# A change to a kernel

A Trainium2 kernel in raw Bass. Each change is traced through the code before it is run; then its result is given, and at the end why.

## The inputs

The reference program's inputs, by name, type and shape:

~~~text
x: float32 [128, 128, 128]
adj: float32 [128, 128, 128]
L0_gnn_W1: float32 [5, 128, 256]
L0_gnn_b1: float32 [5, 256]
L0_gnn_W2: float32 [5, 256, 128]
L0_gnn_b2: float32 [5, 128]
L0_gnn_fusion_w: float32 [5]
L0_ffn_Wr: float32 [128, 8]
L0_ffn_br: float32 [8]
L0_ffn_ln_g: float32 [8, 128]
L0_ffn_ln_b: float32 [8, 128]
L0_ffn_W1: float32 [8, 128, 512]
L0_ffn_b1: float32 [8, 512]
L0_ffn_W2: float32 [8, 512, 128]
L0_ffn_b2: float32 [8, 128]
~~~

## The kernel

This version passes the check below. Parts that the changes do not touch are left out, as marked.

~~~python
from contextlib import ExitStack
import concourse.bass as bass
import numpy as np
from concourse import mybir
ALU = mybir.AluOpType
ACT = mybir.ActivationFunctionType
AX_X = mybir.AxisListType.X
F32 = mybir.dt.float32
F16 = mybir.dt.float16
BF16 = mybir.dt.bfloat16
I32 = mybir.dt.int32
B = N = D = 128
GROUPS = [[(0, 25)], [(0, 9)], [(0, 1), (9, 6)], [(6, 3), (12, 3)], [(3, 3), (9, 3)]]
SIZE = [sum(c for _, c in r) for r in GROUPS]
# ... lines 15 to 23 left out
E, H = 8, 512
HC = H // 128
PAIRS = E * (E - 1) // 2
CH = 32
CHUNKS = [32, 64, 96, 0]
GRP = CH // 4
MEAN, NBIAS, RSTD, WA, WB, TOKEN = 0, 128, 129, 130, 131, 132
ROW = 133
# ... lines 32 to 39 stand in the diff
S4096 = S64 * S64
NOWHERE = 1 << 20
NEG = -1e30
def build(nc, x, adj, gW1, gb1, gW2, gb2, fusion, Wr, br, ln_g, ln_b, W1, b1, W2, b2, out):
    with ExitStack() as ctx:
        def sb(name, shape, dt=F32):
            return ctx.enter_context(nc.sbuf_tensor(name, shape, dt))
        def sem(name):
            return ctx.enter_context(nc.semaphore(name))
# ... lines 49 to 51 left out
        pay_dram = nc.dram_tensor("pay_rows", [(DUMMY + 1) * 128, ROW], F32).ap()
        out_rows = out.rearrange("b n d -> (b n) d")
        bank = [ctx.enter_context(nc.psum_tensor(f"bank{i}", [128, 512], F32)) for i in range(8)]
        pay = sb("pay", [128, N, ROW])
        slot = sb("slot", [128, N], I32)
# ... lines 57 to 76 left out
        wr = sb("wr", [128, E])
        brb = sb("brb", [128, E])
        rev = sb("rev", [128, E])
        logit = sb("logit", [128, CH, E])
# ... lines 81 to 87 left out
        pick = scratch[:, 0:CH * E].rearrange("p (n e) -> p n e", e=E)
        score = scratch[:, CH * E:2 * CH * E].rearrange("p (n e) -> p n e", e=E)
        inpair = scratch[0:PAIRS, 0:TABLE]
        ahead = scratch[0:PAIRS, TABLE:2 * TABLE]
# ... lines 92 to 94 left out
        ident = sb("ident", [128, 128])
        vrow = sb("vrow", [1, 3, PAIRS])
        one = sb("one", [1, 1])
        tri = sb("tri", [PAIRS, PAIRS])
        tline = sb("tline", [PAIRS, TABLE])
# ... lines 100 to 106 stand in the diff
        stage = sb("stage", [128, E * H * 2])
# ... lines 108 to 116 stand in the diff
        at0 += NG * NG
        acomp = split_w[:, at0:at0 + OFF2[5]]
        at0 += OFF2[5]
        nt_sb = split_w[:, at0:at0 + OFF2[5]]
# ... lines 121 to 132 stand in the diff
        def take(words, dt=F32):
            v = flat[:, at[0]:at[0] + words]
            at[0] += words
            return v if dt == F32 else v.bitcast(dt)
        prow = [take(ROW) for _ in range(RING)]
# ... lines 138 to 148 stand in the diff
        in_chunk = [sem(f"in_chunk{c}") for c in range(4)]
        in_router = sem("in_router")
        in_experts = sem("in_experts")
# ... lines 152 to 159 left out
        zeros = sem("zeros")
# ... lines 161 to 185 left out
        logits_taken = sem("logits_taken")
# ... lines 187 to 189 left out
        rank_ready = sem("rank_ready")
        rank_taken = sem("rank_taken")
        slots_ready = sem("slots_ready")
# ... lines 193 to 201 stand in the diff
        vcol_ready = sem("vcol_ready")
        member_ready = sem("member_ready")
        trow_ready = sem("trow_ready")
# ... lines 205 to 225 stand in the diff
            sp.dma_start(pay[:, 16:NG, 0:D], x[:, 16:NG, :]).then_inc(in_graph, 16)
            sp.dma_start(adjs[:, :].rearrange("p (i j) -> p i j", j=NG), adj[:, 0:NG, 0:NG]).then_inc(in_adj, 16)
# ... lines 228 to 230 left out
            sp.dma_start(brb[:, :], br.rearrange("(o e) -> o e", o=1).to_broadcast([128, E])).then_inc(in_router, 16)
            sp.dma_start(gw1[:, :, :], gW1.rearrange("g d h -> d g h")).then_inc(in_gw, 16)
            sp.dma_start(gw2[:, :, :, :], gW2.rearrange("g (c p) d -> p g c d", c=2)).then_inc(in_gw, 16)
            with nc.allow_non_contiguous_dma(reason="small bias columns"):
# ... lines 235 to 239 left out
            for g in range(5):
                to = 0
                for first, count in GROUPS[g]:
                    sp.dma_start(xg_dram[g][:, to * D:(to + count) * D],
                                 xn[:, first:first + count, :].rearrange("p i d -> p (i d)")).then_inc(xg_out, 16)
                    to += count
# ... lines 246 to 252 left out
            sp.dma_start(w1f, W1.rearrange("e d h -> d e h")).then_inc(in_experts, 16)
            for c in range(HC):
                sp.dma_start(w2f[:, :, c, :], W2[:, c * 128:(c + 1) * 128, :].rearrange("e p d -> p e d")).then_inc(in_experts, 16)
# ... lines 256 to 262 stand in the diff
                g, q = QUADS[i]
                p = ROWS[g]
# ... lines 265 to 282 left out
            sp.wait_ge(o_ready, NQ)
            for r in (0, 32):
# ... lines 285 to 292 stand in the diff
            sp.dma_start(pay_dram[DUMMY * 128:(DUMMY + 1) * 128, :], padding[:, :]).then_inc(pads_out, 16)
            sp.wait_ge(table_ready, 1)
            for p in range(PAIRS):
                r = sp.value_load(padint[0:1, p:p + 1], min_val=0, max_val=DUMMY * 128 - 128)
                sp.dma_start(pay_dram[bass.ds(r, 128), :], padding[:, :]).then_inc(pads_out, 16)
# ... lines 298 to 304 stand in the diff
                sp.dma_start(prow[s], pay_dram[bass.ds(r, 128), :]).then_inc(in_tile[s], 16)
            for t in range(RING):
                load_tile(t, t, None)
            with sp.Fori(1, TILES // RING) as i:
                for s in range(RING):
                    load_tile(i * RING + s, s, i)
            for t in range(TILES, TABLE):
                load_tile(t, t - TILES, TILES // RING)
            for s in range(RING):
                sp.wait_ge(out_tile[s], TILES // RING * 16)
        @block.gpsimd
        def _(pool):
            nc.gpsimd.memset(padding[:, :], 0.0).then_inc(zeros, 1)
            nc.gpsimd.memset(ones16[:, :], 1.0).then_inc(zeros, 1)
            nc.gpsimd.memset(ident[:, :], 0.0).then_inc(zeros, 1)
            nc.gpsimd.memset(below[:, :], 0.0).then_inc(zeros, 1)
            nc.gpsimd.memset(tri[:, :], 1.0).then_inc(zeros, 1)
            for g in range(4):
# ... lines 323 to 329 stand in the diff
            pool.wait_ge(zeros, 15)
            nc.gpsimd.memset(restart[:, :, 0:1], 0.0)
            nc.gpsimd.iota(padding[:, TOKEN:TOKEN + 1].bitcast(I32), pattern=[[0, 1]], base=NOWHERE, channel_multiplier=0)
            nc.gpsimd.affine_select(out=ident[:, :], in_=ident[:, :], compare_op=ALU.not_equal, fill=1.0, base=0,
# ... lines 334 to 338 left out
            for g in range(4):
                nc.gpsimd.affine_select(out=mask[g][:, :], in_=mask[g][:, :], compare_op=ALU.is_ge, fill=0.0,
                                        base=0, pattern=[[-SIZE[g], BATCHES[g]]], channel_multiplier=1).then_inc(zeros, 1)
            pool.wait_ge(zeros, 19)
# ... lines 343 to 345 left out
            nc.gpsimd.iota(pay[:, :, TOKEN:TOKEN + 1].bitcast(I32), pattern=[[1, N], [0, 1]], base=0, channel_multiplier=N)
            for dst, pattern, base, mult in (
                (rev[:, :], [[-1, E]], E, 0), (pairs[:, :], [[1, PAIRS]], 0, 0),
                (tline[:, :], [[1, TABLE]], 0, 0), (vrow[:, 2, :], [[REGION, PAIRS]], -2 * DUMMY, 0),
                (tadd[:, 2, :], [[1, TABLE]], 2 * DUMMY, 0), (padrow[:, 0, :], [[REGION * 128, PAIRS]], 0, 0),
            ):
                nc.gpsimd.iota(dst, pattern=pattern, base=base, channel_multiplier=mult,
                               allow_small_or_imprecise_dtypes=True)
            first = 0
            for a in range(E - 1):
                k = E - 1 - a
                nc.gpsimd.memset(vrow[:, 0, first:first + k], float(a))
                nc.gpsimd.iota(vrow[:, 1, first:first + k], pattern=[[1, k]], base=a + 1, channel_multiplier=0,
                               allow_small_or_imprecise_dtypes=True)
                first += k
            nc.gpsimd.memset(tadd[:, 0:2, :], 0.0).then_inc(consts, 1)
            for c in range(4):
                pool.wait_ge(slots_ready, c + 1)
                for n in range(CHUNKS[c], CHUNKS[c] + CH):
                    nc.gpsimd.indirect_dma_start(
# ... lines 366 to 390 stand in the diff
            def link(ins):
                own[0] += 1
                ins.then_inc(act_own, 1)
                act.wait_ge(act_own, own[0])
            act.wait_ge(consts, 1)
            act.wait_ge(var_ready, 1)
            nc.scalar.activation(ln[:, 1, 0:NG], ln[:, 0, 0:NG], ACT.Sqrt, bias=epsc[:, :]).then_inc(root_ready, 1)
            act.wait_ge(deg_ready, 1)
            nc.scalar.activation(deg[:, 3, :], deg[:, 2, :], ACT.Sqrt).then_inc(root_ready, 1)
            def root1(c):
                act.wait_ge(var_ready, 2 + 2 * c)
                nc.scalar.activation(ln[:, 1, :], ln[:, 0, :], ACT.Sqrt, bias=epsc[:, :]).then_inc(root_ready, 1)
            def root2(c):
                act.wait_ge(var_ready, 3 + 2 * c)
                nc.scalar.activation(ln[:, 4, :], ln[:, 3, :], ACT.Sqrt, bias=epsc[:, :]).then_inc(root_ready, 1)
            def normalise(c):
                act.wait_ge(ln_ready, c + 1)
                for j in range(GRP):
# ... lines 409 to 411 left out
                    for n in range(4):
                        m = 4 * j + n
                        last = nc.scalar.activation(y[:, k % 2, n, :], pay[:, CHUNKS[c] + m, 0:D], ACT.Identity,
                                                    bias=ln[:, 5, m:m + 1], scale=ln[:, 2, m:m + 1])
# ... lines 416 to 419 left out
            def take_yT(k):
# ... lines 421 to 423 left out
                nc.scalar.activation(yT[:, k % 2, :], bank[5 + k % 2][:, :], ACT.Copy).then_inc(yT_ready, 1)
# ... lines 425 to 432 left out
            nc.scalar.activation(fus[:, :], fus[:, :], ACT.Exp, bias=fstat[:, 0:1], accum_out=fstat[:, 1:2])\
                .then_inc(fexp_ready, 1)
            def quad(i):
# ... lines 436 to 440 left out
                for c in range(2):
                    last = nc.scalar.activation(hs[:, i % 2, c, 0:p4], bank[1 + c][:, 0:p4], ACT.Relu,
                                                bias=gb1s[:, g, c:c + 1])
# ... lines 444 to 446 left out
            def post(i):
                g, q = QUADS[i]
                p = ROWS[g]
                act.wait_ge(gpre_ready, i + 1)
# ... lines 451 to 460 stand in the diff
                        root2(c)
                    if i == first + 3:
# ... lines 463 to 503 stand in the diff
            pe.wait_ge(in_router, 32)
            def transposes(k):
# ... lines 506 to 510 left out
                for n in range(4):
                    last = nc.tensor.transpose(bank[5 + k % 2][:, n * 128:(n + 1) * 128], y[:, k % 2, n, :], ident[:, :])
                last.then_inc(yt_ready, 1)
            def logits(k):
                pe.wait_ge(yT_ready, k + 1)
                if k % GRP == 0 and k >= GRP:
                    pe.wait_ge(logits_taken, k // GRP)
                for n in range(4):
                    col = (4 * (k % GRP) + n) * E
                    last = nc.tensor.matmul(bank[7][:, col:col + E], yT[:, k % 2, n * 128:(n + 1) * 128], wr[:, :],
# ... lines 521 to 528 left out
            def ranks(c):
                pe.wait_ge(hot_ready, c + 1)
                half = PAIRS // 2
                for b in range(2):
                    s = slice(b * half, (b + 1) * half)
                    o = bank[5 + b][:, 0:half * CH].rearrange("p (a n) -> p a n", n=CH)
# ... lines 535 to 540 left out
            def z(i):
# ... lines 542 to 546 left out
                for k in range(4):
                    last = nc.tensor.matmul(bank[0][:, k * p:(k + 1) * p], xpack[0:p, i % 2, k, :], bd[0:p, i % 2, k, 0:p],
                                            start=True, stop=True)
                last.then_inc(z_ready, 1)
            def h(i):
# ... lines 552 to 556 left out
                for c in range(2):
                    last = nc.tensor.matmul(bank[1 + c][:, 0:p4], gw1[:, g, c * 128:(c + 1) * 128], zs[:, i % 2, 0:p4],
                                            start=True, stop=True)
                last.then_inc(h_ready, 1)
            def s_(i):
# ... lines 562 to 566 left out
                for k in range(4):
                    for c in range(2):
                        last = nc.tensor.matmul(bank[3][0:p, k * D:(k + 1) * D], hs[:, i % 2, c, k * p:(k + 1) * p],
                                                gw2[:, g, c, :], start=(c == 0), stop=(c == 1))
                last.then_inc(s_ready, 1)
            def o(i):
# ... lines 573 to 576 left out
                    pe.wait_ge(gpre_ready, i)
                for k in range(4):
# ... lines 579 to 584 stand in the diff
            z(0)
            for i in range(NQ):
                h(i)
                if i >= 1:
                    o(i - 1)
# ... lines 590 to 607 stand in the diff
            nc.tensor.matmul(bank[1][0:PAIRS, 0:1], seen[:, 4, :], ones16[:, 0:1], start=True, stop=True)
            nc.tensor.matmul(bank[2][0:1, 0:PAIRS], ones16[:, 0:1], seen[:, 4, :], start=True, stop=True).then_inc(cnt_ready, 1)
            pe.wait_ge(ntile_ready, 1)
            nc.tensor.matmul(bank[3][0:PAIRS, 0:1], tri[:, :], tcnt[:, 1:2], start=True, stop=True)
            for k in range(3):
                last = nc.tensor.matmul(bank[3][0:PAIRS, 1 + k:2 + k], vrow[:, k, :], one[:, :], start=True, stop=True)
            last.then_inc(tincl_ready, 1)
            pe.wait_ge(member_ready, 1)
            for k in range(3):
# ... lines 617 to 680 stand in the diff
            V = nc.vector
            def link(ins):
                own[0] += 1
# ... lines 684 to 689 stand in the diff
                link(last)
                me, mo, qe, qo = (stat[:, 0:count, k] for k in (1, 4, 2, 5))
                V.tensor_tensor(small[:, 0, 0:count], me, mo, ALU.subtract)
                V.tensor_tensor(small[:, 1, 0:count], me, mo, ALU.add)
                link(V.tensor_tensor(small[:, 2, 0:count], qe, qo, ALU.add))
                link(V.scalar_tensor_tensor(out=small[:, 3, 0:count], in0=small[:, 0, 0:count], scalar=D / 4.0,
                                            in1=small[:, 0, 0:count], op0=ALU.mult, op1=ALU.mult))
                link(V.tensor_tensor(small[:, 4, 0:count], small[:, 2, 0:count], small[:, 3, 0:count], ALU.add))
                V.tensor_scalar(ln[:, 0, 0:count], small[:, 4, 0:count], 1.0 / D, None, ALU.mult).then_inc(var_ready, 1)
# ... lines 699 to 702 left out
            link(V.scalar_tensor_tensor(out=ln[:, 5, 0:NG], in0=small[:, 1, 0:NG], scalar=-0.5, in1=ln[:, 2, 0:NG],
                                        op0=ALU.mult, op1=ALU.mult))
            for j in range(NG):
                last = V.tensor_scalar(xn[:, j, :], pay[:, j, 0:D], ln[:, 2, j:j + 1], ln[:, 5, j:j + 1],
                                       ALU.mult, ALU.add)
            last.then_inc(xn_done, 1)
            dve.wait_ge(in_adj, 16)
            link(V.tensor_scalar(adjs[:, 0:NG * NG:NG + 1], adjs[:, 0:NG * NG:NG + 1], 1.0, None, ALU.add))
# ... lines 711 to 726 left out
            V.tensor_tensor(deg[:, 2, :], deg[:, 0, :], deg[:, 1, :], ALU.add).then_inc(deg_ready, 1)
# ... lines 728 to 748 left out
            def norms2(c):
# ... lines 750 to 753 left out
                V.tensor_scalar(small[:, 3, :], small[:, 1, :], -0.5, None, ALU.mult).then_inc(var_ready, 1)
                link(V.scalar_tensor_tensor(out=ln[:, 5, :], in0=small[:, 1, :], scalar=-0.5, in1=ln[:, 2, :],
                                            op0=ALU.mult, op1=ALU.mult))
            def norms3(c):
# ... lines 758 to 762 left out
                V.tensor_tensor(row[:, :, NBIAS], small[:, 3, :], row[:, :, RSTD], ALU.mult).then_inc(ln_ready, 1)
            def over(v):
                return v.rearrange("p (n o) -> p n o", o=1).to_broadcast([128, CH, E])
            def route(c):
# ... lines 767 to 769 left out
                V.tensor_tensor(logit[:, :, :], bank[7][:, 0:CH * E].rearrange("p (n e) -> p n e", e=E), brbb, ALU.add)\
                    .then_inc(logits_taken, 1)
                dve.wait_ge(logits_taken, c + 1)
# ... lines 773 to 781 left out
                V.tensor_tensor(small[:, 5, :], small[:, 1, :], small[:, 0, :], ALU.subtract).then_inc(gap_ready, 1)
# ... lines 783 to 797 left out
                V.tensor_tensor(seen[:, c + 1, :], seen[:, c, :], running[:, :, CH - 1], ALU.add).then_inc(seen_ready, 1)
                V.tensor_scalar(small[:, 14, :], small[:, 13, :], float(REGION * 128), None, ALU.mult).then_inc(hot_ready, 1)
# ... lines 800 to 832 left out
            def blocks(i):
# ... lines 834 to 838 left out
                for k in range(4):
                    last = V.tensor_tensor(
                        bd[0:p, i % 2, k, 0:p].rearrange("p (b n) -> p b n", n=s),
                        npack[0:p, i % 2, k, 0:s].rearrange("p (o n) -> p o n", o=1).to_broadcast([p, n, s]),
                        mask[min(g, 3)][0:p, :].rearrange("p (b o) -> p b o", o=1).to_broadcast([p, n, s]), ALU.mult)
                last.then_inc(bd_ready, 1)
            def take_z(i):
# ... lines 846 to 849 left out
                V.tensor_copy(zs[:, i % 2, 0:p4], bank[0][:, 0:p4]).then_inc(zs_ready, 1)
            def take_s(i):
# ... lines 852 to 855 left out
                V.tensor_copy(ss[0:p, i % 2, :, :], bank[3][0:p, :].rearrange("p (k d) -> p k d", d=D)).then_inc(ss_ready, 1)
            def take_o(i):
# ... lines 858 to 862 left out
                V.scalar_tensor_tensor(
                    out=gpre[0:p, :, :], in0=bank[4][0:p, :].rearrange("p (k d) -> p k d", d=D),
# ... lines 865 to 878 stand in the diff
            for i in range(NQ):
                if i >= 1:
                    take_o(i - 1)
                    if i + 1 < NQ:
                        blocks(i + 1)
# ... lines 884 to 890 stand in the diff
                        norms2(c)
                    if i == first + 3:
                        norms3(c)
                    if i == first + 5:
# ... lines 895 to 909 stand in the diff
                col = OFF[g]
                for first, count in GROUPS[g]:
                    v = pay[:, first:first + count, 0:D]
                    last = V.tensor_tensor(v, v, gl[:, col:col + count, :], ALU.add)
                    col += count
                    if g < 4 or first != GROUPS[4][-1][0]:
# ... lines 916 to 923 left out
            V.tensor_tensor(padint[:, :], bank[2][0:1, 0:PAIRS], padrow[:, 0, :], ALU.add)
            link(V.tensor_scalar(tint[:, 0:1], bank[1][0:PAIRS, 0:1], 127.0, None, ALU.add))
# ... lines 926 to 928 left out
            link(V.tensor_copy(tcnt[:, 2:3], bank[3][0:PAIRS, 0:1]))
            link(V.tensor_tensor(tcnt[:, 3:4], tcnt[:, 2:3], tcnt[:, 1:2], ALU.subtract))
            V.tensor_copy(tcnt[:, 4:6], bank[3][0:PAIRS, 1:3])
            V.tensor_tensor(tcnt[:, 6:7], bank[3][0:PAIRS, 3:4], tcnt[:, 3:4], ALU.subtract)
            V.tensor_scalar(ahead[:, :], tline[:, :], tcnt[:, 3:4], None, ALU.is_ge)
            link(V.tensor_scalar(inpair[:, :], tline[:, :], tcnt[:, 2:3], None, ALU.is_ge))
            V.tensor_tensor(inpair[:, :], ahead[:, :], inpair[:, :], ALU.subtract).then_inc(member_ready, 1)
# ... lines 936 to 990 stand in the diff
    import numpy as _np
    import concourse.bacc as _bacc
# ... lines 993 to 1000 left out
    args.append(nc.dram_tensor("out_0", (B, N, D), _mybir.dt.float32, kind="ExternalOutput").ap())
# ... lines 1002 to 1004 left out
~~~

## The check

Each version is built for the chip and then run in the instruction-level simulator with its race detector on. The run must end, and the outputs must be finite and agree with the reference within bounds. A version can fail by a data race, a semaphore race, a deadlock, NaN or inf, wrong values, a read of memory that it has not written, or a refusal by the build. The simulator fills memory that was never written with NaN and refuses most reads of bytes that still belong to an earlier tile.

## Change 1, to the kernel above

~~~diff
--- before.py
+++ after.py
@@ -32,8 +32,12 @@
 REGION = B * N // 128 + 1
 DUMMY = PAIRS * REGION
 TILES = B * N // 128 + PAIRS
-RING = 6
+RING = 12
 AHEAD = 2
+BACK = 2
+UNITS = 2 * RING
+WRING = 8
+BLOCK = 4 * H + D
 TABLE = TILES + AHEAD
 EPS = 1e-5
 S64 = 64.0
@@ -100,7 +104,8 @@
         tcnt = sb("tcnt", [PAIRS, 8])
         tint = sb("tint", [PAIRS, 2], I32)
         tadd = sb("tadd", [1, 4, TABLE])
-        table = sb("table", [1, 3, TABLE], I32)
+        experts = sb("experts", [1, TABLE, 2], I32)
+        place_of = sb("place_of", [1, TABLE], I32)
         padrow = sb("padrow", [1, 2, PAIRS])
         padint = sb("padint", [1, PAIRS], I32)
         padding = sb("padding", [128, ROW])
@@ -108,9 +113,15 @@
         w1f = stage[:, 0:E * H].rearrange("p (e h) -> p e h", e=E)
         w2f = stage[:, E * H:2 * E * H].rearrange("p (e c d) -> p e c d", e=E, c=HC)
         gl = stage[:, 0:COLS * D].rearrange("p (i d) -> p i d", d=D)
-        split_w = sb("split_w", [128, 2 * E * H])
-        w1s = split_w[:, 0:E * H].bitcast(F16).rearrange("p (e t h) -> p e t h", e=E, t=2)
-        w2s = split_w[:, E * H:2 * E * H].bitcast(F16).rearrange("p (e t h) -> p e t h", e=E, t=2)
+        split_w = sb("split_w", [128, E * BLOCK // 2])
+        blocks_w = split_w[:, :].bitcast(F16).rearrange("p (e w) -> p e w", e=E)
+        w1s = blocks_w[:, :, 0:2 * H].rearrange("p e (t h) -> p e t h", t=2)
+        w2s = blocks_w[:, :, 2 * H:4 * H].rearrange("p e (c t d) -> p e c t d", c=HC, t=2)
+        b2s = blocks_w[:, :, 4 * H:BLOCK]
+        last_block = split_w[:, (E - 1) * BLOCK // 2:E * BLOCK // 2]
+        b1f = last_block[0:E, 0:H]
+        mix = last_block[:, H:H + 2 * D].rearrange("p (a m) -> p a m", a=2)
+        pick64 = last_block[0:E, H + 2 * D:H + 4 * D].rearrange("p (a m) -> p a m", a=2)
         xn = split_w[:, 0:NG * D].rearrange("p (i d) -> p i d", d=D)
         at0 = NG * D
         adjs = split_w[:, at0:at0 + NG * NG]
@@ -121,12 +132,10 @@
         lng = sb("lng", [128, E])
         lnb = sb("lnb", [128, E])
         g64 = sb("g64", [128, E])
-        b1s = sb("b1s", [128, E * HC])
-        b1t = sb("b1t", [128, E * HC])
-        b2s = sb("b2s", [128, E * D], F16)
         b2f = zs[0:33, :, :].rearrange("p a n -> p (a n)")
         b2hi = bd[0:33, 0, :, :].rearrange("p k n -> p (k n)").bitcast(F16)
         ones64 = sb("ones64", [128, 128], F16)
+        ident16 = sb("ident16", [128, 128], F16)
         epsc = sb("epsc", [128, 1])
         flat = pay[:, :, :].rearrange("p n r -> p (n r)")
         at = [0]
@@ -138,11 +147,13 @@
         orow = [take(D) for _ in range(RING)]
         at[0] += at[0] % 2
         xnt = [take(D) for _ in range(2)]
-        xh = [take(D // 2, F16) for _ in range(2)]
-        xl = [take(D // 2, F16) for _ in range(2)]
+        xsplit = [take(D, F16) for _ in range(2)]
+        xT = [take(D, F16) for _ in range(2)]
         hid = [take(H) for _ in range(4)]
         hh = [take(H // 2, F16) for _ in range(4)]
         hl = [take(H // 2, F16) for _ in range(4)]
+        wbuf = [take(BLOCK // 2, F16) for _ in range(WRING)]
+        assert at[0] <= N * ROW
         in_graph = sem("in_graph")
         in_adj = sem("in_adj")
         in_gw = sem("in_gw")
@@ -193,9 +204,10 @@
         rows_out = sem("rows_out")
         seen_ready = sem("seen_ready")
         w_high = sem("w_high")
-        w_done = sem("w_done")
-        b1_ready = sem("b1_ready")
         b2_done = sem("b2_done")
+        mix_ready = sem("mix_ready")
+        w1_ready = sem("w1_ready")
+        w_low = sem("w_low")
         cnt_ready = sem("cnt_ready")
         ntile_ready = sem("ntile_ready")
         tincl_ready = sem("tincl_ready")
@@ -205,21 +217,29 @@
         table_ready = sem("table_ready")
         in_tile = [sem(f"in_tile{i}") for i in range(RING)]
         out_tile = [sem(f"out_tile{i}") for i in range(RING)]
-        xn_ready = sem("xn_ready")
+        xin_own = sem("xin_own")
+        xin_ready = sem("xin_ready")
         xt_ready = sem("xt_ready")
-        xh_ready = sem("xh_ready")
-        xl_ready = sem("xl_ready")
+        xT_taken = sem("xT_taken")
+        w_copied = sem("w_copied")
         hid_ready = sem("hid_ready")
         gelu_ready = sem("gelu_ready")
-        hh_ready = sem("hh_ready")
+        high_ready = sem("high_ready")
         split_ready = sem("split_ready")
         e_ready = sem("e_ready")
         half_ready = sem("half_ready")
         row_ready = sem("row_ready")
         row_seen = sem("row_seen")
+        ident_ready = sem("ident_ready")
+        def load_values(ap, engine, max_val):
+            return nc.values_load_multi_w_load_instructions(
+                ap, engines=[engine], min_val=0, max_val=max_val,
+                skip_runtime_bounds_check_because="the table's entries are clamped when it is made")[1]
+        def load_one(ap, engine, max_val):
+            return load_values(ap, engine, max_val)[0]
         block = ctx.enter_context(nc.Block())
-        def node_view(t, first, count):
-            return t[:, first:first + count, 0:D]
+        def x_bank(s):
+            return bank[s % 2][:, 0:D].bitcast(F16)
         @block.sync
         def _(sp):
             sp.dma_start(pay[:, 0:16, 0:D], x[:, 0:16, :]).then_inc(in_graph, 16)
@@ -256,7 +276,7 @@
             with nc.allow_non_contiguous_dma(reason="small columns of scales and biases"):
                 sp.dma_start(lng[:, :], ln_g.rearrange("e d -> d e")).then_inc(in_experts, 16)
                 sp.dma_start(lnb[:, :], ln_b.rearrange("e d -> d e")).then_inc(in_experts, 16)
-                sp.dma_start(b1t[:, :], b1.rearrange("e (c p) -> p (e c)", c=HC)).then_inc(in_experts, 16)
+            sp.dma_start(b1f, b1).then_inc(in_experts, 16)
             sp.wait_ge(xg_out, 16 * sum(len(r) for r in GROUPS))
             sp.wait_ge(nt_out, 16 * 5)
             def load_pack(i):
@@ -285,8 +305,7 @@
                 sp.dma_start(b2f[r:r + 1, :], b2.rearrange("(o e) d -> o (e d)", o=1)).then_inc(in_b2, 16)
             for i in range(2):
                 sp.wait_ge(go_out[i], 16 * (NQ // 2))
-            sp.wait_ge(w_done, 1)
-            sp.wait_ge(b1_ready, 1)
+            sp.wait_ge(w_low, 2 * E)
             for g in range(5):
                 sp.dma_start(gl[:, OFF[g]:OFF[g + 1], :].rearrange("p i d -> p (i d)"), go_dram[g]).then_inc(in_gl, 16)
             sp.wait_ge(consts, 1)
@@ -298,7 +317,7 @@
             sp.wait_ge(pads_out, 16 * (PAIRS + 1))
             sp.wait_ge(rows_out, 16 * N)
             def load_tile(t, s, round_):
-                r = sp.value_load(table[0:1, 2, bass.ds(t, 1)], min_val=0, max_val=DUMMY)
+                r = load_one(place_of[0:1, bass.ds(t, 1)], mybir.EngineType.SP, DUMMY)
                 r = sp.snap(r * 128)
                 if round_ is not None:
                     sp.wait_ge(out_tile[s], round_ * 16)
@@ -323,7 +342,7 @@
                 nc.gpsimd.memset(mask[g][:, :], 1.0).then_inc(zeros, 1)
             nc.gpsimd.memset(epsc[:, :], EPS).then_inc(zeros, 1)
             nc.gpsimd.memset(ones64[:, :], S64).then_inc(zeros, 1)
-            nc.gpsimd.memset(b2s[:, :], 0.0).then_inc(zeros, 1)
+            nc.gpsimd.memset(pick64, 0.0).then_inc(zeros, 1)
             nc.gpsimd.memset(one[:, :], 1.0).then_inc(zeros, 1)
             nc.gpsimd.memset(seen[:, 0, :], 0.0).then_inc(zeros, 1)
             nc.gpsimd.memset(restart[:, :, :], 1.0).then_inc(zeros, 1)
@@ -366,25 +385,45 @@
                         out=pay_dram, out_offset=bass.IndirectOffsetOnAxis(ap=slot[:, n:n + 1], axis=0),
                         in_=pay[:, n, :], in_offset=None).then_inc(rows_out, 16)
             last_token = pool.to_reg(B * N - 1)
-            def scatter(t, s):
-                pool.wait_ge(row_ready, t + 1)
+            def prepare(t, s, i, n):
+                pool.wait_ge(in_tile[s % RING], 16 * (i + 1 + s // RING))
+                pool.sem_inc(row_seen, 1)
+                if n is not None:
+                    pool.wait_ge(xt_ready, n)
+                    pool.sem_inc(row_seen, 1)
+                nc.gpsimd.tensor_scalar(xnt[s % 2][:, 1:D], prow[s % RING][:, 1:D], prow[s % RING][:, RSTD:RSTD + 1],
+                                        prow[s % RING][:, NBIAS:NBIAS + 1], ALU.mult, ALU.add).then_inc(xin_own, 1)
+                own = 2 * t + 1
+                pool.wait_ge(xin_own, own)
+                pool.sem_inc(row_seen, 1)
+                nc.gpsimd.tensor_copy(xsplit[s % 2][:, 0:D], xnt[s % 2]).then_inc(xin_own, 1)
+                pool.wait_ge(xin_own, own + 1)
+                nc.gpsimd.tensor_tensor(xsplit[s % 2][:, D:2 * D], xnt[s % 2], xsplit[s % 2][:, 0:D], ALU.subtract)\
+                    .then_inc(xin_ready, 1)
+            def scatter(s, n):
+                pool.wait_ge(row_ready, n)
                 pool.sem_inc(row_seen, 1)
                 nc.gpsimd.indirect_dma_start(
                     out=out_rows, out_offset=bass.IndirectOffsetOnAxis(ap=prow[s][:, TOKEN:TOKEN + 1].bitcast(I32), axis=0),
                     in_=orow[s], in_offset=None, bounds_check=last_token, oob_is_err=False).then_inc(out_tile[s], 16)
+            pool.sem_inc(row_ready, 2 * 4)
+            pool.wait_ge(rows_out, 16 * N)
+            for k in range(2):
+                nc.gpsimd.memset(xnt[k][:, 0:1], S64).then_inc(zeros, 1)
+            pool.wait_ge(zeros, 21)
+            for t in range(AHEAD):
+                prepare(t, t, 0, None)
             for t in range(RING):
-                scatter(t, t)
+                prepare(t + AHEAD, t + AHEAD, 0, t + 1)
+                if t >= 4:
+                    scatter(t - 4, 2 * t + 1)
             with pool.Fori(1, TILES // RING) as i:
                 for s in range(RING):
-                    scatter(i * RING + s, s)
-        def expert_high(act):
-            act.wait_ge(in_experts, 16 * (1 + HC + 3))
-            nc.scalar.activation(g64[:, :], lng[:, :], ACT.Copy, scale=S64).then_inc(w_high, 1)
-            act.wait_ge(w_high, 1)
-            for e in range(E):
-                nc.scalar.activation(w1s[:, e, 0, :], w1f[:, e, :], ACT.Copy, scale=g64[:, e:e + 1])
-                nc.scalar.activation(w2s[:, e, 0, :], w2f[:, e, :, :].rearrange("p c d -> p (c d)"), ACT.Copy,
-                                     scale=S64).then_inc(w_high, 1)
+                    t = i * RING + s
+                    prepare(t + AHEAD, s + AHEAD, i, t + 1)
+                    scatter((s - 4) % RING, 2 * t + 1)
+            for t in range(TILES, TILES + 4):
+                scatter((t - 4) % RING, 2 * t + 1)
         @block.scalar
         def _(act):
             own = [0]
@@ -451,10 +490,16 @@
                 if i >= 2:
                     act.wait_ge(go_out[i % 2], 16 * (i // 2))
                 nc.scalar.activation(gpost[0:p, i % 2, :, :], gpre[0:p, :, :], ACT.Relu).then_inc(gpost_ready, 1)
+            def expert_high(e):
+                if e == 0:
+                    act.wait_ge(in_experts, 16 * (1 + HC + 3))
+                act.wait_ge(w1_ready, e + 1)
+                nc.scalar.activation(w1s[:, e, 0, :], bank[7][:, :], ACT.Copy)
+                nc.scalar.activation(w2s[:, e, :, 0, :], w2f[:, e, :, :], ACT.Copy, scale=S64).then_inc(w_high, 1)
             act.wait_ge(in_gw, 16 * 5)
             for i in range(NQ):
                 quad(i)
-                for c, first in ((1, 0), (2, 8)):
+                for c, first in ((1, 0), (2, 5)):
                     if i == first + 1:
                         root1(c)
                     if i == first + 2:
@@ -463,41 +508,42 @@
                         normalise(c)
                     if i == first + 5:
                         gap_exp(c)
-                if i == 15:
-                    expert_high(act)
+                if 10 <= i < 10 + E:
+                    expert_high(i - 10)
             post(NQ - 1)
             root1(3)
             root2(3)
             normalise(3)
             gap_exp(3)
-            def high_x(t, s):
-                act.wait_ge(xt_ready, t + 1)
-                nc.scalar.activation(xh[s % 2], bank[s % 2][:, 0:128], ACT.Copy).then_inc(xh_ready, 1)
-            def gelu(t, s, k):
-                u = 2 * t + k
-                v = (2 * s + k) % 4
-                e = act.value_load(table[0:1, k, bass.ds(t, 1)], min_val=0, max_val=E - 1)
-                act.wait_ge(hid_ready, u + 1)
-                for c in range(HC):
-                    last = nc.scalar.activation(hid[v][:, c * 128:(c + 1) * 128], bank[2 + v][:, c * 128:(c + 1) * 128],
-                                                ACT.Gelu, bias=b1s[:, bass.ds(e * HC + c, 1)], scale=1.0 / S4096)
-                last.then_inc(gelu_ready, 1)
-            act.wait_ge(table_ready, 1)
+            def take_x(s, n):
+                act.wait_ge(xt_ready, n)
+                nc.scalar.activation(xT[s % 2], x_bank(s), ACT.Copy).then_inc(xT_taken, 2)
+            def gelu(v, n):
+                act.wait_ge(hid_ready, n)
+                act.wait_ge(split_ready, n)
+                nc.scalar.activation(hid[v % 4], bank[2 + v % 4][:, :], ACT.Gelu, scale=1.0 / S4096).then_inc(gelu_ready, 1)
+            def high(v, n):
+                act.wait_ge(gelu_ready, n)
+                act.wait_ge(e_ready, n)
+                nc.scalar.activation(hh[v % 4], hid[v % 4], ACT.Copy, scale=S64).then_inc(high_ready, 1)
+            act.sem_inc(gelu_ready, 1)
+            act.sem_inc(high_ready, 2)
             act.wait_ge(rows_out, 16 * N)
-            high_x(0, 0)
-            for t in range(RING):
-                high_x(t + 1, t + 1)
-                for k in range(2):
-                    if 2 * t + k >= 4:
-                        act.wait_ge(split_ready, 2 * t + k - 3)
-                    gelu(t, t, k)
+            take_x(0, 1)
+            for u in range(UNITS):
+                gelu(u, u + 1)
+                if u >= 1:
+                    high(u - 1, u + 1)
+                if u % 2 == 0:
+                    take_x(u // 2 + 1, u // 2 + 2)
             with act.Fori(1, TILES // RING) as i:
-                for s in range(RING):
-                    t = i * RING + s
-                    high_x(t + 1, s + 1)
-                    for k in range(2):
-                        act.wait_ge(split_ready, 2 * t + k - 3)
-                        gelu(t, s, k)
+                for v in range(UNITS):
+                    n = act.snap(i * UNITS + (v + 1))
+                    gelu(v, n)
+                    high(v - 1, n)
+                    if v % 2 == 0:
+                        take_x(v // 2 + 1, i * RING + (v // 2 + 2))
+            high(2 * TILES - 1, 2 * TILES + 1)
         @block.tensor
         def _(pe):
             pe.wait_ge(consts, 1)
@@ -579,6 +625,15 @@
                     last = nc.tensor.matmul(bank[4][0:p, k * D:(k + 1) * D], bd[0:p, i % 2, k, 0:p], ss[0:p, i % 2, k, :],
                                             start=True, stop=True)
                 last.then_inc(o_ready, 1)
+            def mix_first(e):
+                if e == 0:
+                    pe.wait_ge(in_experts, 16 * (1 + HC + 3))
+                    pe.wait_ge(logits_taken, 3)
+                else:
+                    pe.wait_ge(w_low, 2 * e - 1)
+                pe.wait_ge(mix_ready, e + 1)
+                nc.tensor.matmul(bank[7][:, :], mix[:, e % 2, :], w1f[:, e, :], start=True, stop=False)
+                nc.tensor.matmul(bank[7][:, :], pick64[:, e % 2, :], b1f, start=False, stop=True).then_inc(w1_ready, 1)
             route(0)
             ranks(0)
             pe.wait_ge(in_gw, 16 * 5)
@@ -590,18 +645,14 @@
                 if i + 1 < NQ:
                     z(i + 1)
                 s_(i)
-                for c, first in ((1, 0), (2, 8)):
+                if 10 <= i < 10 + E:
+                    mix_first(i - 10)
+                for c, first in ((1, 0), (2, 5)):
                     if i == first + 3:
                         route(c)
                     if i == first + 6:
                         ranks(c)
             o(NQ - 1)
-            pe.wait_ge(in_experts, 16 * (1 + HC + 3))
-            for e in range(E):
-                for c in range(HC):
-                    last = nc.tensor.matmul(bank[0][:, e * HC + c:e * HC + c + 1], w1f[:, e, c * 128:(c + 1) * 128],
-                                            lnb[:, e:e + 1], start=True, stop=True)
-            last.then_inc(b1_ready, 1)
             route(3)
             ranks(3)
             pe.wait_ge(seen_ready, 4)
@@ -617,64 +668,60 @@
                 last = nc.tensor.matmul(bank[4][0:1, k * TABLE:(k + 1) * TABLE], tcnt[:, 4 + k:5 + k], inpair[:, :],
                                         start=True, stop=True)
             last.then_inc(trow_ready, 1)
-            def turn(t, s):
-                pe.wait_ge(xn_ready, t + 1)
-                nc.tensor.transpose(bank[s % 2][:, 0:128], xnt[s % 2], ident[:, :]).then_inc(xt_ready, 1)
-            def first_layer(t, s, k, e):
-                v = (2 * s + k) % 4
+            def turn(s, n):
+                pe.wait_ge(xin_ready, n)
+                for part in range(2):
+                    last = nc.tensor.transpose(x_bank(s)[:, part * D:(part + 1) * D],
+                                               xsplit[s % 2][:, part * D:(part + 1) * D], ident16[:, :])
+                last.then_inc(xt_ready, 1)
+            def first_layer(v, n):
+                if v % 2 == 0:
+                    pe.wait_ge(xT_taken, n)
+                pe.wait_ge(w_copied, n)
+                w, x2 = wbuf[v % WRING], xT[v // 2 % 2]
                 for c in range(HC):
-                    o = bank[2 + v][:, c * 128:(c + 1) * 128]
-                    w = [w1s[:, bass.ds(e, 1), part, c * 128:(c + 1) * 128].rearrange("p o h -> p (o h)") for part in range(2)]
-                    nc.tensor.matmul(o, w[0], xh[s % 2], start=True, stop=False)
-                    nc.tensor.matmul(o, w[0], xl[s % 2], start=False, stop=False)
-                    last = nc.tensor.matmul(o, w[1], xh[s % 2], start=False, stop=True)
+                    o = bank[2 + v % 4][:, c * 128:(c + 1) * 128]
+                    wh, wl = (w[:, part * H + c * 128:part * H + (c + 1) * 128] for part in range(2))
+                    nc.tensor.matmul(o, wh, x2[:, 0:D], start=True, stop=False)
+                    nc.tensor.matmul(o, wh, x2[:, D:2 * D], start=False, stop=False)
+                    last = nc.tensor.matmul(o, wl, x2[:, 0:D], start=False, stop=True)
                 last.then_inc(hid_ready, 1)
-            def second_layer(s, k, e):
-                v = (2 * s + k) % 4
-                o = bank[6 + s % 2][:, k * 128:(k + 1) * 128]
-                nc.tensor.matmul(o, ones64[:, :], b2s[:, bass.ds(e * D, D)], start=True, stop=False)
+            def second_layer(v, n):
+                if v % 2 == 0:
+                    pe.wait_ge(row_ready, n)
+                w = wbuf[v % WRING][:, 2 * H:BLOCK]
+                o = bank[6 + v // 2 % 2][:, v % 2 * D:(v % 2 + 1) * D]
+                nc.tensor.matmul(o, ones64[:, :], w[:, 2 * H:2 * H + D], start=True, stop=False)
                 for c in range(HC):
-                    w = [w2s[:, bass.ds(e, 1), part, c * D:(c + 1) * D].rearrange("p o d -> p (o d)") for part in range(2)]
-                    a, b = hh[v][:, c * 128:(c + 1) * 128], hl[v][:, c * 128:(c + 1) * 128]
-                    nc.tensor.matmul(o, a, w[0], start=False, stop=False)
-                    nc.tensor.matmul(o, a, w[1], start=False, stop=False)
-                    last = nc.tensor.matmul(o, b, w[0], start=False, stop=(c == HC - 1))
+                    wh, wl = (w[:, (2 * c + part) * D:(2 * c + part + 1) * D] for part in range(2))
+                    a, b = hh[v % 4][:, c * 128:(c + 1) * 128], hl[v % 4][:, c * 128:(c + 1) * 128]
+                    nc.tensor.matmul(o, a, wh, start=False, stop=False)
+                    nc.tensor.matmul(o, a, wl, start=False, stop=False)
+                    last = nc.tensor.matmul(o, b, wh, start=False, stop=(c == HC - 1))
                 last.then_inc(e_ready, 1)
-            def expert(t, k):
-                return pe.value_load(table[0:1, k, bass.ds(t, 1)], min_val=0, max_val=E - 1)
-            pe.wait_ge(table_ready, 1)
+            pe.sem_inc(e_ready, 5)
+            pe.wait_ge(rows_out, 16 * N)
+            pe.wait_ge(ident_ready, 1)
             pe.wait_ge(b2_done, 1)
-            turn(0, 0)
-            for t in range(RING):
-                turn(t + 1, t + 1)
-                for k in range(2):
-                    u = 2 * t + k
-                    pe.wait_ge(xl_ready, t + 1)
-                    if u >= 4:
-                        pe.wait_ge(gelu_ready, u - 3)
-                    first_layer(t, t, k, expert(t, k))
-                    if t >= 1:
-                        pe.wait_ge(split_ready, u - 1)
-                        if t >= 3:
-                            pe.wait_ge(row_ready, t - 2)
-                        second_layer(t - 1, k, expert(t - 1, k))
+            turn(0, 1)
+            for u in range(UNITS):
+                if u % 2 == 0:
+                    turn(u // 2 + 1, u // 2 + 2)
+                pe.wait_ge(split_ready, u + 1)
+                first_layer(u, u + 1)
+                if u >= 2 * BACK:
+                    second_layer(u - 2 * BACK, u + 1)
             with pe.Fori(1, TILES // RING) as i:
-                for s in range(RING):
-                    t = i * RING + s
-                    turn(t + 1, s + 1)
-                    for k in range(2):
-                        e = expert(t, k)
-                        pe.wait_ge(xl_ready, t + 1)
-                        pe.wait_ge(gelu_ready, 2 * t + k - 3)
-                        first_layer(t, s, k, e)
-                        e = expert(t - 1, k)
-                        pe.wait_ge(split_ready, 2 * t + k - 1)
-                        pe.wait_ge(row_ready, t - 2)
-                        second_layer(s - 1, k, e)
-            for k in range(2):
-                pe.wait_ge(split_ready, 2 * TILES - 1 + k)
-                pe.wait_ge(row_ready, TILES - 2)
-                second_layer(TILES - 1, k, expert(TILES - 1, k))
+                for v in range(UNITS):
+                    n = pe.snap(i * UNITS + (v + 1))
+                    if v % 2 == 0:
+                        turn(v // 2 + 1, i * RING + (v // 2 + 2))
+                    pe.wait_ge(split_ready, n)
+                    first_layer(v, n)
+                    second_layer(v - 2 * BACK, n)
+            for u in range(2 * TILES, 2 * TILES + 2 * BACK):
+                pe.wait_ge(split_ready, u + 1)
+                second_layer(u - 2 * BACK, u + 1)
         @block.vector
         def _(dve):
             own = [0]
@@ -684,6 +731,7 @@
                 ins.then_inc(vec, 1)
                 dve.wait_ge(vec, own[0])
             dve.wait_ge(consts, 1)
+            V.tensor_copy(ident16[:, :], ident[:, :]).then_inc(ident_ready, 1)
             def moments(first, count):
                 for j in range(count):
                     last = V.bn_stats(stat[:, j, :], pay[:, first + j, 0:D])
@@ -865,14 +913,22 @@
                     scalar=fus[0:p, g:g + 1],
                     in1=wb2[0:p, g, :].rearrange("p (o d) -> p o d", o=1).to_broadcast([p, 4, D]),
                     op0=ALU.mult, op1=ALU.add).then_inc(gpre_ready, 1)
-            def expert_low():
-                for e in range(E):
-                    dve.wait_ge(w_high, e + 2)
-                    V.scalar_tensor_tensor(out=w1s[:, e, 1, :], in0=w1f[:, e, :], scalar=g64[:, e:e + 1],
-                                           in1=w1s[:, e, 0, :], op0=ALU.mult, op1=ALU.subtract)
-                    last = V.scalar_tensor_tensor(out=w2s[:, e, 1, :], in0=w2f[:, e, :, :].rearrange("p c d -> p (c d)"),
-                                                  scalar=S64, in1=w2s[:, e, 0, :], op0=ALU.mult, op1=ALU.subtract)
-                last.then_inc(w_done, 1)
+            def mix_for(e):
+                if e == 0:
+                    dve.wait_ge(in_experts, 16 * (1 + HC + 3))
+                    link(V.tensor_scalar(g64[:, :], lng[:, :], S64, None, ALU.mult))
+                elif e >= 2:
+                    dve.wait_ge(w1_ready, e - 1)
+                V.tensor_scalar(pick64[:, e % 2, 0:1], ident[0:E, e:e + 1], S64, None, ALU.mult)
+                link(V.tensor_scalar(mix[:, e % 2, :], ident[:, :], g64[:, e:e + 1], None, ALU.mult))
+                link(V.tensor_scalar(mix[0:1, e % 2, :], ones64[0:1, :], lng[0:1, e:e + 1], -1.0, ALU.mult, ALU.mult))
+                V.tensor_scalar(mix[:, e % 2, 0:1], lnb[:, e:e + 1], S64, None, ALU.mult).then_inc(mix_ready, 1)
+            def expert_low(e):
+                dve.wait_ge(w_high, e + 1)
+                V.tensor_tensor(w1s[:, e, 1, :], bank[7][:, :], w1s[:, e, 0, :], ALU.subtract).then_inc(w_low, 1)
+                V.memset(b2s[:, e, :], 0.0)
+                V.scalar_tensor_tensor(out=w2s[:, e, :, 1, :], in0=w2f[:, e, :, :], scalar=S64,
+                                       in1=w2s[:, e, :, 0, :], op0=ALU.mult, op1=ALU.subtract).then_inc(w_low, 1)
             blocks(0)
             blocks(1)
             take_z(0)
@@ -884,7 +940,7 @@
                 if i + 1 < NQ:
                     take_z(i + 1)
                 take_s(i)
-                for c, first in ((1, 0), (2, 8)):
+                for c, first in ((1, 0), (2, 5)):
                     if i == first:
                         norms(c)
                     if i == first + 2:
@@ -895,15 +951,16 @@
                         route(c)
                     if i == first + 7:
                         place(c)
-                if i == 16:
-                    expert_low()
+                if 9 <= i < 9 + E:
+                    mix_for(i - 9)
+                if 10 <= i < 10 + E:
+                    expert_low(i - 10)
             take_o(NQ - 1)
-            dve.wait_ge(b1_ready, 1)
-            V.tensor_tensor(b1s[:, :], bank[0][:, 0:E * HC], b1t[:, :], ALU.add)
             dve.wait_ge(in_b2, 32)
-            V.tensor_scalar(b2s[0:1, :], b2f[0:1, :], S64, None, ALU.mult)
-            link(V.tensor_scalar(b2hi[32:33, :], b2f[32:33, :], S64, None, ALU.mult))
-            V.scalar_tensor_tensor(out=b2s[32:33, :], in0=b2f[32:33, :], scalar=S64, in1=b2hi[32:33, :],
+            by_e = (lambda v: v.rearrange("p (e d) -> p e d", e=E))
+            V.tensor_scalar(b2s[0:1, :, :], by_e(b2f[0:1, :]), S64, None, ALU.mult)
+            link(V.tensor_scalar(b2hi[32:33, 0:E * D], b2f[32:33, :], S64, None, ALU.mult))
+            V.scalar_tensor_tensor(out=b2s[32:33, :, :], in0=by_e(b2f[32:33, :]), scalar=S64, in1=by_e(b2hi[32:33, 0:E * D]),
                                    op0=ALU.mult, op1=ALU.subtract).then_inc(b2_done, 1)
             dve.wait_ge(in_gl, 16 * 5)
             for g in range(5):
@@ -936,55 +993,53 @@
             dve.wait_ge(trow_ready, 1)
             link(V.tensor_tensor(tadd[:, 0:3, :], bank[4][0:1, 0:3 * TABLE].rearrange("p (k t) -> p k t", k=3),
                                  tadd[:, 0:3, :], ALU.add))
-            V.tensor_copy(table[:, 0:2, :], tadd[:, 0:2, :])
-            V.tensor_scalar(table[:, 2, :], tadd[:, 2, :], float(DUMMY), None, ALU.min).then_inc(table_ready, 1)
-            def norm_tile(s):
-                V.tensor_scalar(xnt[s % 2], prow[s % RING][:, 0:D], prow[s % RING][:, RSTD:RSTD + 1],
-                                prow[s % RING][:, NBIAS:NBIAS + 1], ALU.mult, ALU.add).then_inc(xn_ready, 1)
-            def low_x(t, s):
-                dve.wait_ge(xh_ready, t + 1)
-                V.tensor_tensor(xl[s % 2], bank[s % 2][:, 0:128], xh[s % 2], ALU.subtract).then_inc(xl_ready, 1)
-            def split(u, v):
-                dve.wait_ge(gelu_ready, u + 1)
-                V.tensor_scalar(hh[v], hid[v], S64, None, ALU.mult).then_inc(hh_ready, 1)
-                dve.wait_ge(hh_ready, u + 1)
-                V.scalar_tensor_tensor(out=hl[v], in0=hid[v], scalar=S64, in1=hh[v], op0=ALU.mult,
+            V.tensor_copy(experts[:, :, :].rearrange("p t k -> p k t"), tadd[:, 0:2, :])
+            V.tensor_scalar(place_of[:, :], tadd[:, 2, :], float(DUMMY), None, ALU.min).then_inc(table_ready, 1)
+            def copy_weights(t, s):
+                pair = load_values(experts[0:1, bass.ds(t, 1), :].rearrange("p t k -> p (t k)"), mybir.EngineType.DVE, E - 1)
+                for k in range(2):
+                    V.tensor_copy(wbuf[(2 * s + k) % WRING], blocks_w[:, bass.ds(pair[k], 1), :].rearrange("p e w -> p (e w)"))\
+                        .then_inc(w_copied, 1)
+            def low(v, n):
+                dve.wait_ge(high_ready, n)
+                V.scalar_tensor_tensor(out=hl[v % 4], in0=hid[v % 4], scalar=S64, in1=hh[v % 4], op0=ALU.mult,
                                        op1=ALU.subtract).then_inc(split_ready, 1)
             def combine(t, s):
                 r, b = prow[s % RING], bank[6 + s % 2]
-                dve.wait_ge(e_ready, 2 * t + 2)
                 V.scalar_tensor_tensor(out=orow[s % RING], in0=b[:, 0:D], scalar=r[:, WA:WA + 1], in1=r[:, 0:D],
                                        op0=ALU.mult, op1=ALU.add).then_inc(half_ready, 1)
                 dve.wait_ge(half_ready, t + 1)
                 V.scalar_tensor_tensor(out=orow[s % RING], in0=b[:, D:2 * D], scalar=r[:, WB:WB + 1], in1=orow[s % RING],
-                                       op0=ALU.mult, op1=ALU.add).then_inc(row_ready, 1)
-            def tile_step(t, s, i):
-                first = isinstance(t, int)
-                if not first or t >= 1:
-                    split(2 * t - 1, (2 * s - 1) % 4)
-                nxt = (s + 2) % RING
-                dve.wait_ge(in_tile[nxt], 16 * (i + 1 + (s + 2) // RING))
-                dve.wait_ge(xt_ready, t + 1)
-                norm_tile(s + 2)
-                low_x(t + 1, s + 1)
-                if not first or t >= 2:
-                    combine(t - 2, s - 2)
-                if not first or t >= 3:
-                    dve.wait_ge(e_ready, 2 * t - 3)
-                split(2 * t, (2 * s) % 4)
-            dve.wait_ge(in_tile[0], 16)
-            norm_tile(0)
-            dve.wait_ge(in_tile[1], 16)
-            norm_tile(1)
-            low_x(0, 0)
-            for t in range(RING):
-                tile_step(t, t, 0)
+                                       op0=ALU.mult, op1=ALU.add).then_inc(row_ready, 2)
+            dve.sem_inc(split_ready, 4)
+            dve.wait_ge(rows_out, 16 * N)
+            dve.wait_ge(table_ready, 1)
+            copy_weights(0, 0)
+            for u in range(UNITS):
+                t = u // 2
+                dve.wait_ge(e_ready, u + 1)
+                if u % 2 == 0:
+                    copy_weights(t + 1, t + 1)
+                    if t >= 3:
+                        combine(t - 3, t - 3)
+                if u >= 2:
+                    low(u - 2, u + 1)
             with dve.Fori(1, TILES // RING) as i:
-                for s in range(RING):
-                    tile_step(i * RING + s, s, i)
-            combine(TILES - 2, TILES - 2)
-            split(2 * TILES - 1, (2 * TILES - 1) % 4)
-            combine(TILES - 1, TILES - 1)
+                for v in range(UNITS):
+                    t = i * RING + v // 2
+                    n = dve.snap(i * UNITS + (v + 1))
+                    dve.wait_ge(e_ready, n)
+                    if v % 2 == 0:
+                        copy_weights(t + 1, v // 2 + 1)
+                        combine(t - 3, v // 2 - 3)
+                    low(v - 2, n)
+            for u in range(2 * TILES, 2 * TILES + 5):
+                t = u // 2
+                dve.wait_ge(e_ready, u + 1)
+                if u % 2 == 0:
+                    combine(t - 3, t - 3)
+                if u < 2 * TILES + 2:
+                    low(u - 2, u + 1)
 _INS = ['x', 'adj', 'L0_gnn_W1', 'L0_gnn_b1', 'L0_gnn_W2', 'L0_gnn_b2', 'L0_gnn_fusion_w', 'L0_ffn_Wr', 'L0_ffn_br',
         'L0_ffn_ln_g', 'L0_ffn_ln_b', 'L0_ffn_W1', 'L0_ffn_b1', 'L0_ffn_W2', 'L0_ffn_b2']
 def kernel(**inputs):
~~~

### Trace

1. The diff, hunk by hunk.
- Constants: RING 6 to 12, UNITS 24, WRING 8, BLOCK 4*512+128 = 2176.
- `table` becomes `experts` and `place_of`.
- `split_w` holds eight blocks (w1 hi/lo, w2 hi/lo, b2). `b1f`, `mix`, `pick64` lie in block 7.
- b1s, b1t and b2s go; `ident16` comes. The `pay` overlay gains xsplit, xT and wbuf.
- Semaphores are renamed, some primed by `sem_inc`. SP waits `w_low`.
- Pool gains `prepare`. ACT takes `take_x`, `gelu`, `high`. PE gets `mix_first` and a new unit loop. DVE gets `mix_for`, `expert_low(e)`, `copy_weights`, `low`, `combine`.
- Chunk 2 starts at i=5, not 8.

2. Space. split_w grows 8192 to 8704 words, +2048 B, and ident16 adds 256 B. b2s frees 2048 B, b1s and b1t 256 B; table equals its replacements per entry. TABLE stays 158, so the net is zero. Overlay: 1596+1536+256+256+256+2048+1024+1024+8704 = 16700 words, under 128*133 = 17024, so the assert holds. TILES = 156 = 13*12.

3. Do the early users of split_w collide with block 7? Group sizes are 25, 9, 7, 6, 6, so NG = 25. xn, adjs, acomp, nt_sb take 3200+625+827+827 = 5479 words; block 7 starts at 7616. Blocks 0 to 5 overwrite the old data from i=10. SP waited xg_out and nt_out before any pack load, and ACT at i=10 depends on packs.

4. Block 7 aliasing. b1f is words 0..511 (w1s[7]), mix 512..767 and pick64 768..1023 (w2s[7]), b2s 1024..1087. `expert_high(7)` waits `w1_ready` 8, the completion of `mix_first(7)`, the last reader of all three. The in_experts count 1+4+3 = 8 is met by w1f, four w2f, lng, lnb, b1f.

5. Is the mix algebra right? The diagonal is 64*g, row 0 is -64*g0, column 0 is 64*lnb, and pick64 adds 64*b1[e] to output row 0. Output row m is 64(g_m w_m - g_0 w_0). As a normalised row sums to zero, the missing x_0 term is supplied; input 0 is S64. The result scale 1/4096 shows x already carries 64, so the constant matches. Row and column writes are linked, giving [0,0] = 64*lnb0.

6. Bank 7. `mix_first(0)` waits logits_taken 3 (route(2), DVE i=10, before expert_low(0)). `mix_first(e)` waits `w_low` 2e-1, the increment of the low subtraction for e-1. DVE's read waits `w_high`, after ACT's read, so no collision. mix buffer reuse waits w1_ready e-1. Later route(3) writes bank 7 only after normalise(3), fed by DVE norms that follow expert_low(7). No cycle appears: mix_for(e) is at i=9+e, mix_first(e) at i=10+e. Eight experts from i=10 need NQ at least 18; batches 4, 8, 16, 16, 16 would give 8+4+2+2+2 = 18, but BATCHES is left out.

7. gl overwrites stage after `w_low` 16, incremented by DVE's last w2f read. PE and ACT reads reach it through w1_ready and w_high. b2s is memset per e, then rows 0 and 32 are written by DVE after its `in_b2` wait, which follows `take_o(17)` through `gpre_ready` and `gpost_ready`.

8. Chunk 2 at i=5. On DVE the order is route(1), norms(2) at 5, place(1), norms2(2) at 7. norms2 reads `small` plane 1 and norms3 plane 3, so place(1) now sits between. place is left out; route's visible planes are 0, 1, 5, 13, 14. Its order against norms(2) at i=5 is route first. Each semaphore keeps its order. This stays an unseen risk.

9. The x path. Pool's xin_own counts 2t+1 and 2t+2 match. prepare(t+2) waits xt_ready t+1, so the buffer's last transpose is done. zeros: 15+4+2 = 21. Both transposes are fp16 to fp16 in 128 even unit-step columns, which the Trainium skill's PSUM page says land at their own addresses. take_x(t) adds 2, so first_layer(2t) waiting 2t+1 really needs 2t+2: tile t. xT reuse: turn(t') is issued after first_layer(2t'-3), and xt_ready follows it.

10. Unit loop, general u.
- first_layer(u): split_ready ≥ u+1 with 4 primed means low(u-4) done, so gelu(u-4) has left bank 2+u%4.
- second_layer(u-4) uses the same wait for hl, and hh through high_ready.
- gelu(u): low(u-4) frees hid. high(u-1): gelu_ready primed 1 gives gelu(u-1); e_ready primed 5 gives second_layer(u-5), the last hh reader.
- low(u-2): high_ready primed 2 gives high(u-2); second_layer(u-6) is done.
- copy_weights(u/2+1) writes units u+2, u+3 over u-6, u-5; e_ready ≥ u+1 means second_layer(u-5) done.
- combine(t-3) at u=2t reads units up to u-5, complete.
- Bank 6/7: row_ready is even; ≥ 2t+5 for tile t means 2t+6, combine(t-2) done.

11. Can row_ready's two incrementers confuse a wait? second_layer(0) waits 5, which only Pool's 8 can meet, and combine(0) follows second_layer(1). Pool's increment is therefore first.

12. First trips. PE u=4 needs low(0), DVE u=2, which needs high(0), ACT u=1: all available. PE u=8 needs low(4) and row 9, both DVE u=6, which needs e_ready 7 from PE u=5. Pool t=4 waits combine(0), having prepared tile 6; PE needs only tile 3. In the middle, v=0 uses index -1, slot 3 of four, correct as 24 is divisible by 4 and 8.

13. Last trips. turn(156) needs xin_ready 157; Pool makes 158. copy_weights(156) reads an entry outside all pairs, sum 0, expert 0. PE tail u=315 waits 316 = 4+312. DVE u=316 waits 317 = 5+312. high(311) waits gelu_ready 313 = 1+312. combine covers 153, 154, 155. out_tile ends at 13*16 each; tiles 156, 157 read the dummy padding rows.

14. Ring buffers prow/orow. SP reloads slot s after out_tile[s]; that scatter waits for row_ready, thus combine's reads. Pool at t needs tile t+2, whose slot held t-10, scattered already. DVE's prow read is ordered through in_tile, Pool, PE and e_ready. The overlay's first writes follow rows_out on every engine. turn's banks 0 and 1 come after table_ready through in_tile; banks 2 to 7 after w_copied.

15. Operands: Pool touches SBUF only, DVE has one PSUM input at most, narrow PSUM writes are transposes. The weight copy reads blocks written by ACT (w_high seen) and DVE itself, with b2 finished long before.

16. Weighing: no fault was found in the printed lines. The riskiest new access is the copy into wbuf over units u-6 and u-5, closed by `dve.wait_ge(e_ready, n)` with `pe.sem_inc(e_ready, 5)`. The remaining doubt is the unseen place(1) between norms(2) and norms2(2), and acceptance of the multi-value load. The forecast is a pass.

Verdict before the run: it passes the check (chance of passing: 77 in 100).

### Result

The version passed the check.

## Why change 1 passed

A near version deadlocked:

~~~text
DeadlockException: Deadlock detected!
simulate(): machine quiescent with 5 timeline(s) still parked — deadlock:
  The program has branches, so an instruction said to be still to come may never run.
  Core 0: DVE is stuck at I-7013 (UnconditionalBranch, just after kernel.py:1012): e_ready (Sem199) is 317 and must be >= 318. Everything found on this core that adds to it has run; PE I-5145 (Matmult, kernel.py:700) is the last in program order.
  Core 0: SP is stuck at I-7021 (EventSemaphore): barrier_Pool_Activation_PE_DVE_SP_release (Sem97) is 0 and must be >= 1. PL I-7024 (EventSemaphore) would add 4, but comes 1 instruction after I-7023, where PL is stuck.
[cut]
~~~

From that version to this one:

~~~diff
--- before.py
+++ after.py
@@ -1034,5 +1034,5 @@
                         combine(t - 3, v // 2 - 3)
                     low(v - 2, n)
-            for u in range(2 * TILES, 2 * TILES + 6):
+            for u in range(2 * TILES, 2 * TILES + 5):
                 t = u // 2
                 dve.wait_ge(e_ready, u + 1)
~~~

One place that is easily broken is the drain after the loops, where no wait may exceed the primed value plus the increments. `pe.sem_inc(e_ready, 5)` adds 5 and the 2 * 156 = 312 calls of `second_layer` add one each, so `e_ready` ends at 317.

Here the DVE tail is `range(2 * TILES, 2 * TILES + 5)`. Its last trip, u = 316, waits for 317 and is met. That trip also runs `combine(155, 155)`, the last tile; `low` stops after u = 313, with unit 311. Nothing is left for a further trip.

The near version ends the range at `2 * TILES + 6`. Trip u = 317 waits for 318, and the message says exactly that: `e_ready` "is 317 and must be >= 318", with everything that adds to it already run, PE I-5145 being the last in program order. SP is parked at the closing barrier, behind DVE. The extra trip would have done no work, since 317 is odd and above the `low` limit.

The rule comes from the code and the message: a wait must not ask for more than all increments together give.

On a chip. No chip run of this version is shown, and a pass in the simulator leaves that open.

The trace in hindsight. The forecast was right. Step 13 decided it: "DVE u=316 waits 317 = 5+312" is the very total in the near version's message, and it also lists combines 153, 154 and 155. Step 10 supports it with the primed offsets. Step 6 left NQ open because BATCHES is left out; the pass settles that at least 18 trips run, since SP waits for `w_low` 16. Step 8 left `place(1)` between `norms(2)` and `norms2(2)` open; the simulator pass settles it for the check only. The acceptance of the multi-value load, doubted in step 16, is settled by the build.

To carry over. When a software-pipelined loop uses primed semaphores, add the primed value to all increments and compare the sum with the wait of the last drain trip, then check that this trip still covers the last unit of work.
